# A change to a kernel

A Trainium2 kernel in raw Bass. Each change is traced through the code before it is run; then its result is given, and at the end why.

## The inputs

From the reference program:

~~~python
kernel_name = 'mk_adj_ffn_d4_adj_r2_8b2232'
~~~

The reference program's inputs, by name, type and shape:

~~~text
x: float32 [64, 128, 128]
adj: float32 [64, 128, 128]
L0_gnn_W_rel: float32 [128, 128]
L0_gnn_b_rel: float32 [128]
L0_gnn_W_root: float32 [128, 128]
L0_gnn_ln_gamma: float32 [128]
L0_gnn_ln_beta: float32 [128]
L0_ffn_U_i: float32 [128, 128]
L0_ffn_V_i: float32 [128, 128]
L0_ffn_b_i: float32 [128]
L0_ffn_U_f: float32 [128, 128]
L0_ffn_V_f: float32 [128, 128]
L0_ffn_b_f: float32 [128]
L0_ffn_U_c: float32 [128, 128]
L0_ffn_V_c: float32 [128, 128]
L0_ffn_b_c: float32 [128]
L0_ffn_U_o: float32 [128, 128]
L0_ffn_V_o: float32 [128, 128]
L0_ffn_b_o: float32 [128]
L1_gnn_weight: float32 [256, 128]
L1_gnn_bias: float32 [128]
L1_ffn_Wr: float32 [128, 8]
L1_ffn_br: float32 [8]
L1_ffn_W1: float32 [8, 128, 256]
L1_ffn_b1: float32 [8, 256]
L1_ffn_W2: float32 [8, 256, 128]
L1_ffn_b2: float32 [8, 128]
L1_ffn_gamma: float32 [128]
L1_ffn_beta: float32 [128]
L2_gnn_Wq: float32 [128, 128]
L2_gnn_Wk: float32 [128, 128]
L2_gnn_Wv: float32 [128, 128]
L2_gnn_Wo: float32 [128, 128]
L2_gnn_bo: float32 [128]
L2_ffn_Wr: float32 [128, 8]
L2_ffn_W1s: float32 [128, 512]
L2_ffn_b1s: float32 [512]
L2_ffn_W2s: float32 [512, 128]
L2_ffn_b2s: float32 [128]
L2_ffn_W1p: float32 [8, 128, 512]
L2_ffn_b1p: float32 [8, 512]
L2_ffn_W2p: float32 [8, 512, 128]
L2_ffn_b2p: float32 [8, 128]
L3_gnn_weight: float32 [128, 128]
L3_gnn_bias: float32 [128]
L3_ffn_router_w: float32 [32, 128]
L3_ffn_router_b: float32 [32]
L3_ffn_W1: float32 [32, 128, 32]
L3_ffn_b1: float32 [32, 32]
L3_ffn_W2: float32 [32, 32, 128]
L3_ffn_b2: float32 [32, 128]
~~~

## The kernel

This version passes the check below. Parts that the changes do not touch are left out, as marked.

~~~python
import concourse.bass as bass
from concourse import mybir
from contextlib import ExitStack
FP32 = mybir.dt.float32
INT32 = mybir.dt.int32
UINT32 = mybir.dt.uint32
ALU = mybir.AluOpType
ACT = mybir.ActivationFunctionType
AX = mybir.AxisListType
P = 128
B, T, H = 64, 128, 128
G = 4
NG = B // G
GW = G * T
# ... lines 15 to 17 left out
E1, F1 = 8, 256
C1 = F1 // P
HEADS = 8
HD = H // HEADS
HP = 32
# ... lines 23 to 31 left out
STEPS = 8
def pipelined(eng, n, parts):
    depth = max(lag for lag, _ in parts)
    first = depth + 2 + depth % 2
# ... lines 36 to 47 left out
def in_turn(n, parts):
    depth = max(lag for lag, _ in parts)
    for j in range(n + depth):
        for lag, emit in parts:
            if 0 <= j - lag < n:
                emit(j - lag)
def unrolled(n, parts):
    in_turn(n, [(lag, lambda i, emit=emit: emit(i, i % 2, i // 2)) for lag, emit in parts])
def reused(eng, sem, i, lag, per=1):
    if isinstance(i, int) and i < lag:
        return
    eng.wait_ge(sem, (i - (lag - 1)) * per)
def program(nc, a, out):
    ctx = ExitStack()
    with ctx:
        def sb(name, shape, dt=FP32):
# ... lines 64 to 68 left out
        def lb(name, shape, dt=FP32):
            return layers[0].enter_context(nc.sbuf_tensor(name, shape, dt))
# ... lines 71 to 76 left out
        def sems(phase, names):
            release()
            held.extend(nc.alloc_semaphore(name=f"{phase}_{n}") for n in names.split())
            return type("Signals", (), dict(zip(names.split(), held)))
        X = sb("X", [P, B * H])
        AT = sb("AT", [P, B * T])
        FEAT = sb("FEAT", [P, B * T])
        AUX = sb("AUX", [P, B * T + B])
        EXP = sb("EXP", [P, 6144])
        BANKS = ctx.enter_context(nc.psum_tensor("BANKS", [P, 8, 512], FP32))
        PS = [BANKS[:, k, :] for k in range(8)]
        ident = sb("ident", [P, P])
# ... lines 89 to 92 left out
        STAGE = sb("STAGE", [P, 2, GW])
# ... lines 94 to 96 left out
        STATSB = sb("STATSB", [P, 2, G, 6])
        MVB = sb("MVB", [P, 2, G, 2])
        RSB = sb("RSB", [P, 2, 2, G])
        WA = sb("WA", [P, 2, GW])
        WB = sb("WB", [P, 2, GW])
        WC = sb("WC", [P, 2, GW])
        WD = sb("WD", [P, 2, GW])
        WC2 = sb("WC2", [P, 2, GW])
        WF = sb("WF", [P, 2, GW])
        WE = sb("WE", [P, 2, GW])
        GATES = sb("GATES", [P, 2, B])
        POS = sb("POS", [P, 2, B], INT32)
        def cols(t, i, w=GW, at=0, n=None):
            n = w if n is None else n
            return t[:, i * w + at:i * w + at + n] if isinstance(i, int) else t[:, bass.ds(i * w + at, n)]
        def tile(t, k):
            return t[:, k * T:(k + 1) * T]
# ... lines 114 to 161 left out
            def _(sp):
                weight("rel", [H, H], a["L0_gnn_W_rel"], sp, load0)
                weight("root", [H, H], a["L0_gnn_W_root"], sp, load0)
                weight("g0", [H, 1], column(a["L0_gnn_ln_gamma"]), sp, load0)
                weight("be0", [H, 1], column(a["L0_gnn_ln_beta"]), sp, load0)
                weight("b0", [H, 1], column(a["L0_gnn_b_rel"]), sp, load0)
# ... lines 168 to 175 left out
        with nc.Block() as block:
            @block.sync
            def _(sp):
                def load(i, par, half):
                    reused(sp, s.adjT_ps, i, 2)
                    sin = (s.in0, s.in1)[par]
                    sp.dma_start(STAGE[:, par].rearrange("p (b j) -> p b j", b=G), dgroup(adj_v, i)).then_inc(sin, 16)
                    sp.dma_start(cols(X, i).rearrange("p (b j) -> p b j", b=G), dgroup(x_v, i)).then_inc(sin, 16)
                pipelined(sp, NG, [(0, load)])
            @block.vector
            def _(v):
                def stats(i, par, half):
                    wait_apart(v, (s.in0, s.in1)[par], 32 * half + 32)
                    statistics(v, i, par, STATS, MV, s.raw, s.mv)
                def norm(i, par, half):
# ... lines 191 to 196 left out
                def add(i, par, half):
                    v.wait_ge(s.back, i + 1)
                    v.wait_ge(s.x1, i + 1)
                    v.tensor_tensor(cols(X, i), cols(X, i), PS[4], ALU.add).then_inc(s.x2, 1)
                    wait_apart(v, s.x2, i + 1)
                    statistics(v, i, par, STATSB, MVB, s.raw2, s.mv2)
                def norm2(i, par, half):
                    v.wait_ge(s.rstd2, i + 1)
                    reused(v, s.x_ps, i, 2)
                    normalise(v, i, par, WE, MVB, RSB, 1, s.xn2)
                pipelined(v, NG, [(3, norm2), (1, norm), (0, stats), (2, add)])
            @block.gpsimd
            def _(pool):
                def dev(i, par, half):
# ... lines 211 to 283 left out
        s = sems("rnn", "zero x_even x_odd g i o gt it ot hc ig c ct h w")
# ... lines 285 to 295 left out
        NT = T // STEPS
        with nc.Block() as block:
            @block.sync
            def _(sp):
                for gate in "cio":
                    sp.dma_start(wr["U" + gate][:], a["L0_ffn_U_" + gate]).then_inc(s.w, 16)
                    sp.dma_start(wr["V" + gate][:], a["L0_ffn_V_" + gate]).then_inc(s.w, 16)
                    sp.dma_start(wr["b" + gate][:], column(a["L0_ffn_b_" + gate])).then_inc(s.w, 16)
            @block.gpsimd
            def _(pool):
                pool.memset(HS[:, 0:B], 0.0).then_inc(s.zero, 1)
                pool.memset(cell[:, 1, :], 0.0).then_inc(s.zero, 1)
            @block.tensor
            def _(pe):
                half = STEPS * B // 2
                def inputs(j, par, gate_at, part):
                    gate = "ico"[gate_at]
                    pe.matmul(PS[2 * gate_at + par][:, part * half:(part + 1) * half], wr["U" + gate][:],
                              cols(FEAT, j, STEPS * B, part * half, half), start=(part == 0), stop=False,
                              skip_group_check=True)
# ... lines 316 to 340 stand in the diff
                    for u in range(STEPS):
                        step, sp_ = j * STEPS + u, u % 2
                        for at, (gate, made, done, f) in enumerate((("i", s.i, s.it, ACT.Sigmoid), ("c", s.g, s.gt, ACT.Tanh),
                                                                    ("o", s.o, s.ot, ACT.Sigmoid))):
                            act.wait_ge(made, step + 1)
                            act.activation(gates[:, at, sp_, :], PS[2 * at + par][:, u * B:(u + 1) * B], f,
                                           bias=wr["b" + gate][:]).then_inc(done, 1)
# ... lines 348 to 362 stand in the diff
                        v.wait_ge(s.gt, step + 1)
                        v.wait_ge(s.it, step + 1)
                        v.tensor_tensor(ig[:, q, :], gates[:, 0, q, :], gates[:, 1, q, :], ALU.mult).then_inc(s.ig, 1)
                        v.wait_ge(s.hc, step + 1)
                        v.wait_ge(s.ig, step + 1)
                        v.tensor_tensor(cell[:, q, :], hc[:, q, :], ig[:, q, :], ALU.add).then_inc(s.c, 1)
                        v.wait_ge(s.ot, step + 1)
                        v.wait_ge(s.ct, step + 1)
# ... lines 371 to 381 stand in the diff
        wtop = lb("wtop", [H, H])
        wbot = lb("wbot", [H, H])
# ... lines 384 to 391 stand in the diff
            def _(sp):
                sp.dma_start(wtop[:], a["L1_gnn_weight"][0:H, :]).then_inc(s.w, 16)
                sp.dma_start(wbot[:], a["L1_gnn_weight"][H:2 * H, :]).then_inc(s.w, 16)
                sp.dma_start(b1g[:], column(a["L1_gnn_bias"])).then_inc(s.w, 16)
                def load(i, par, half):
                    reused(sp, s.adjT_ps, i, 2)
                    sp.dma_start(STAGE[:, par].rearrange("p (b j) -> p b j", b=G),
                                 dgroup(adj_v, i)).then_inc((s.in0, s.in1)[par], 16)
                pipelined(sp, NG, [(0, load)])
            @block.gpsimd
            def _(pool):
                def hidden(i, par, half):
                    reused(pool, s.h_ps, i, 2)
                    src = HS_v[:, G * i:G * i + G, :] if isinstance(i, int) else HS_v[:, bass.ds(i * G, G), :]
                    pool.tensor_copy(WF[:, par].rearrange("p (b t) -> p b t", b=G), src).then_inc(s.h, 1)
                def dev(i, par, half):
                    inverse_deviation(pool, i, par, MV, RS, s.mv, s.var, s.rstd)
                def dev2(i, par, half):
                    inverse_deviation(pool, i, par, MVB, RSB, s.mv2, s.var2, s.rstd2)
                pipelined(pool, NG, [(0, hidden), (1, dev), (3, dev2)])
            @block.vector
            def _(v):
                def rows(i, par, half):
                    v.wait_ge((s.in0, s.in1)[par], 16 * half + 16)
                    v.reduce_sum(ROWS[:, par, 0, :], STAGE[:, par].rearrange("p (b j) -> p b j", b=G), AX.X).then_inc(s.sum, 1)
# ... lines 417 to 419 left out
                    v.reciprocal(ROWS[:, par, 0, :], ROWS[:, par, 1, :]).then_inc(s.inv2, 1)
                    v.wait_ge(s.inv2, i + 1)
                    for k in range(G):
                        last = v.tensor_scalar(tile(STAGE[:, par], k), tile(STAGE[:, par], k), ROWS[:, par, 0, k:k + 1],
                                               None, ALU.mult)
                    last.then_inc(s.adjn, 1)
                def add(i, par, half):
                    v.wait_ge(s.h_ps, i + 1)
                    v.tensor_tensor(cols(X, i), cols(X, i), PS[0], ALU.add).then_inc(s.x1, 1)
                    wait_apart(v, s.x1, i + 1)
                    statistics(v, i, par, STATS, MV, s.raw, s.mv)
                def norm(i, par, half):
                    v.wait_ge(s.rstd, i + 1)
                    reused(v, s.x_ps, i, 2)
                    normalise(v, i, par, WA, MV, RS, 1, s.xn)
                def add2(i, par, half):
                    v.wait_ge(s.back, i + 1)
                    v.tensor_tensor(cols(X, i), cols(X, i), PS[5], ALU.add).then_inc(s.x2, 1)
                    wait_apart(v, s.x2, i + 1)
                    statistics(v, i, par, STATSB, MVB, s.raw2, s.mv2)
                def norm2(i, par, half):
# ... lines 441 to 448 stand in the diff
                def hidden(i, par, half):
                    pe.wait_ge(s.h, i + 1)
                    reused(pe, s.x1, i, 1)
                    transpose4(pe, PS[0], WF[:, par], s.h_ps)
                def adjT(i, par, half):
                    pe.wait_ge(s.adjn, i + 1)
                    reused(pe, s.adjT, i, 1)
                    transpose4(pe, PS[1], STAGE[:, par], s.adjT_ps)
                def xT(i, par, half):
                    pe.wait_ge(s.xn, i + 1)
                    reused(pe, s.xT, i, 1)
                    transpose4(pe, PS[2], WA[:, par], s.x_ps)
                def project(i, par, half):
                    pe.wait_ge(s.xT, i + 1)
                    reused(pe, s.xw, i, 1)
                    for k in range(G):
                        last = pe.matmul(tile(PS[3], k), tile(WB[:, par], k), wbot[:], start=True, stop=True)
                    last.then_inc(s.xw_ps, 1)
                def conv(i, par, half):
                    reused(pe, s.relu, i, 1)
                    pe.matmul(PS[4], wtop[:], WB[:, par], start=True, stop=False, skip_group_check=True)
                    pe.wait_ge(s.xw, i + 1)
                    pe.wait_ge(s.adjT, i + 1)
                    for k in range(G):
                        last = pe.matmul(tile(PS[4], k), tile(WC[:, par], k), tile(WC2[:, par], k),
# ... lines 474 to 484 left out
                pipelined(pe, NG, [(3, conv), (2, xT), (0, hidden), (3, back), (2, adjT), (2, project), (4, feat)])
            @block.scalar
            def _(act):
                def adjT(i, par, half):
                    act.wait_ge(s.adjT_ps, i + 1)
                    reused(act, s.conv, i, 2)
                    act.copy(WC2[:, par], PS[1]).then_inc(s.adjT, 1)
                def xT(i, par, half):
                    act.wait_ge(s.x_ps, i + 1)
                    reused(act, s.conv, i, 2)
                    act.copy(WB[:, par], PS[2]).then_inc(s.xT, 1)
                def xw(i, par, half):
                    act.wait_ge(s.xw_ps, i + 1)
                    reused(act, s.conv, i, 2)
                    act.copy(WC[:, par], PS[3]).then_inc(s.xw, 1)
                def relu(i, par, half):
                    act.wait_ge(s.conv, i + 1)
                    reused(act, s.back, i, 2)
                    act.activation(WD[:, par], PS[4], ACT.Relu, bias=b1g[:]).then_inc(s.relu, 1)
                def feat(i, par, half):
                    act.wait_ge(s.y_ps, i + 1)
                    for k in range(G):
                        last = act.activation(cols(FEAT, i, GW, k * T, T), tile(PS[6], k), ACT.Copy,
                                              accum_out=cols(XM, i, G, k, 1))
                    last.then_inc(s.feat, 1)
# ... lines 510 to 516 stand in the diff
        R = lb("R", [B, 18, E1])
        c1 = lb("c1", [B, 6])
        IDXU = lb("IDXU", [B, 8], UINT32)
        IDXF = lb("IDXF", [B, 8])
        DIAG = lb("DIAG", [B, 2, B, 2])
# ... lines 522 to 532 stand in the diff
        with nc.Block() as block:
            @block.sync
            def _(sp):
# ... lines 536 to 552 stand in the diff
                pe.wait_ge(s.wd, 1)
                pe.transpose(PS[2][0:E1, 0:B], R[:, 14, :], ident[0:B, 0:B]).then_inc(s.wdT, 1)
                pe.wait_ge(s.diag2, 1)
# ... lines 556 to 562 stand in the diff
                act.activation(R[:, 2, :], R[:, 0, :], ACT.Exp, bias=c1[:, 0:1], accum_out=c1[:, 1:2]).then_inc(s.e, 1)
                act.wait_ge(s.nm2, 1)
                act.activation(R[:, 8, :], R[:, 6, :], ACT.Exp, bias=c1[:, 2:3], accum_out=c1[:, 3:4]).then_inc(s.e2, 1)
                act.wait_ge(s.d, 1)
# ... lines 567 to 573 stand in the diff
                v.tensor_reduce(c1[:, 0:1], R[:, 0, :], AX.X, ALU.max, negate=True).then_inc(s.nm, 1)
                v.wait_ge(s.e, 1)
                v.reciprocal(R[:, 3, 0:1], c1[:, 1:2]).then_inc(s.rs, 1)
                v.wait_ge(s.rs, 1)
                v.tensor_scalar(R[:, 4, :], R[:, 2, :], R[:, 3, 0:1], None, ALU.mult).then_inc(s.rw, 1)
                v.wait_ge(s.ld, 1)
                v.tensor_scalar(R[:, 5, :], PS[1][0:B, 0:E1], float(T), None, ALU.mult).then_inc(s.l1, 1)
                v.wait_ge(s.l1, 1)
                v.reciprocal(R[:, 7, :], R[:, 5, :]).then_inc(s.l2, 1)
                v.wait_ge(s.l2, 1)
                v.tensor_scalar(R[:, 9, :], R[:, 7, :], CAPACITY, 1.0, ALU.mult, ALU.min).then_inc(s.scl, 1)
                v.wait_ge(s.scl, 1)
                v.tensor_tensor(R[:, 6, :], R[:, 4, :], R[:, 9, :], ALU.mult).then_inc(s.sc, 1)
                v.wait_ge(s.sc, 1)
                v.tensor_reduce(c1[:, 2:3], R[:, 6, :], AX.X, ALU.max, negate=True).then_inc(s.nm2, 1)
                v.wait_ge(s.e2, 1)
                v.reciprocal(R[:, 3, 1:2], c1[:, 3:4]).then_inc(s.rs2, 1)
                v.wait_ge(s.rs2, 1)
                v.tensor_scalar(R[:, 10, :], R[:, 8, :], R[:, 3, 1:2], None, ALU.mult).then_inc(s.rw2, 1)
# ... lines 593 to 596 left out
                v.tensor_tensor(R[:, 11, 0:1], R[:, 12, 1:2], R[:, 12, 0:1], ALU.subtract).then_inc(s.d, 1)
# ... lines 598 to 602 left out
                v.reciprocal(R[:, 13, 0:1], R[:, 11, 2:3]).then_inc(s.w1, 1)
                v.wait_ge(s.w1, 1)
                v.tensor_tensor(R[:, 13, 1:2], R[:, 13, 0:1], R[:, 11, 1:2], ALU.mult).then_inc(s.w2, 1)
                v.wait_ge(s.w2, 1)
                v.wait_ge(s.idf, 1)
                v.tensor_scalar(R[:, 15, :], iota8[0:B, :], IDXF[:, 0:1], R[:, 13, 0:1], ALU.is_equal, ALU.mult).then_inc(s.wd1, 1)
                v.tensor_scalar(R[:, 16, :], iota8[0:B, :], IDXF[:, 1:2], R[:, 13, 1:2], ALU.is_equal, ALU.mult).then_inc(s.wd2, 1)
                v.wait_ge(s.wd1, 1)
                v.wait_ge(s.wd2, 1)
                v.tensor_tensor(R[:, 14, :], R[:, 15, :], R[:, 16, :], ALU.add).then_inc(s.wd, 1)
                for k in range(2):
                    v.tensor_scalar(DIAG[:, 0, :, k], ident[0:B, 0:B], R[:, 13, k:k + 1], None, ALU.mult).then_inc(s.diag, 1)
                    last = v.tensor_scalar(DIAG[:, 1, :, k], ident[0:B, 0:B], IDXF[:, k:k + 1], None, ALU.mult)
                last.then_inc(s.diag2, 1)
                v.wait_ge(s.wdT, 1)
                v.tensor_copy(WDT[:], PS[2][0:E1, 0:B]).then_inc(s.wdTs, 1)
# ... lines 619 to 730 stand in the diff
        WkP = lb("WkP", [P, HEADS, HP])
        WvT = lb("WvT", [P, H])
        WoP = lb("WoP", [P, NC, H])
        bo_b = lb("bo_b", [P, H])
        VAL = AUX
        with nc.Block() as block:
            @block.sync
            def _(sp):
                sp.wait_ge(s.zero, 3)
# ... lines 740 to 743 left out
                sp.dma_start(bo_b[:], a["L2_gnn_bo"].partition_broadcast(P)).then_inc(s.w, 16)
# ... lines 745 to 750 left out
            def _(pool):
                pool.memset(WqP[:], 0.0).then_inc(s.zero, 1)
                pool.memset(WkP[:], 0.0).then_inc(s.zero, 1)
                pool.memset(WoP[:], 0.0).then_inc(s.zero, 1)
                def dev(i, par, half):
                    inverse_deviation(pool, i, par, MV, RS, s.mv, s.var, s.rstd)
                def keep(i, par, half):
                    pool.wait_ge(s.xT, i + 1)
                    pool.tensor_copy(cols(FEAT, i), WB[:, par]).then_inc(s.keep, 1)
                    pool.wait_ge(s.xn, i + 1)
                    x = cols(X, i).rearrange("p (b h) -> p b h", b=G)
                    pool.tensor_tensor(x, x, bo_b[:].unsqueeze(1).to_broadcast([P, G, H]), ALU.add).then_inc(s.x1, 1)
# ... lines 763 to 765 left out
            def _(v):
                def stats(i, par, half):
                    statistics(v, i, par, STATS, MV, s.raw, s.mv)
                def norm(i, par, half):
                    v.wait_ge(s.rstd, i + 1)
                    reused(v, s.x_ps, i, 2)
                    normalise(v, i, par, WA, MV, RS, 1, s.xn)
# ... lines 773 to 807 left out
        NEGMAX = lb("NEGMAX", [P, 2, HEADS])
        with nc.Block() as block:
# ... lines 810 to 819 left out
            def _(pe):
# ... lines 821 to 827 left out
                def scores(i, par, half):
                    pe.wait_ge(s.qk, i + 1)
                    reused(pe, s.ex, i, 1, 2)
                    for j in range(HC):
                        rows = slice(HP * j, HP * (j + 1))
# ... lines 833 to 871 left out
            def _(act):
# ... lines 873 to 876 left out
                def exps(i, par, half):
                    reused(act, s.pT, i, 2, 2)
                    for k in range(2):
                        act.wait_ge(s.top, 2 * i + k + 1)
                        for n in range(4):
                            j, c = 2 * k + n // 2, n % 2
                            last = act.activation(tile(EXS[:, par], 4 * k + n), tile(PS[j], c), ACT.Exp,
                                                  bias=NEGMAX[:, par, 4 * k + n:4 * k + n + 1])
# ... lines 885 to 909 left out
                def add(i, par, half):
                    v.wait_ge(s.y, i + 1)
                    v.tensor_tensor(cols(X, i, H), cols(X, i, H), PS[4][:, 0:H], ALU.add).then_inc(s.x1, 1)
# ... lines 913 to 922 left out
        OH = lb("OH", [P, NG, G, 2, E2])
# ... lines 924 to 947 left out
        with nc.Block() as block:
# ... lines 949 to 965 left out
            def _(pool):
# ... lines 967 to 971 left out
                def dev(i):
                    inverse_deviation(pool, i, i % 2, MV, RS, s.mv, s.var, s.rstd)
# ... lines 974 to 983 left out
            def _(pe):
# ... lines 985 to 994 left out
                def up(i):
# ... lines 996 to 1002 left out
                def down(i):
# ... lines 1004 to 1028 left out
            def _(act):
# ... lines 1030 to 1034 left out
                def gelu(i):
# ... lines 1036 to 1038 left out
                    for c in range(C2):
                        act.wait_ge(s.h_ps, i * C2 + c + 1)
                        act.activation(HSH[:, i % 2, c * GW:(c + 1) * GW], PS[2 + c % 2], ACT.Gelu,
                                       bias=b1_2[:, c:c + 1]).then_inc(s.gelu, 1)
# ... lines 1043 to 1047 left out
            def _(v):
                def stats(i):
                    statistics(v, i, i % 2, STATS, MV, s.raw, s.mv)
                def norm(i):
                    v.wait_ge(s.rstd, i + 1)
                    normalise(v, i, 0, cols(FEAT, i).rearrange("p (o n) -> p o n", o=1), MV[:, i % 2:i % 2 + 1],
                              RS[:, i % 2:i % 2 + 1], 1, s.xn)
# ... lines 1055 to 1095 left out
                def add(i):
                    v.wait_ge(s.y, i + 1)
                    v.tensor_tensor(cols(X, i), cols(X, i), PS[4 + i % 2], ALU.add).then_inc(s.add, 1)
# ... lines 1099 to 1117 left out
        BT = room(4096, C2 * NT2).rearrange("p (c t) -> p c t", c=C2)
# ... lines 1119 to 1129 left out
        with nc.Block() as block:
            @block.gpsimd
            def _(pool):
# ... lines 1133 to 1138 left out
                def first(t):
                    e = pool.value_load(EOFI[0:1, t:t + 1], min_val=0, max_val=E2 - 1)
                    reused(pool, s.h_ps, t, 3)
                    pool.tensor_copy(W1R[:, t % 3, :], W1_2[:, bass.ds(e, 1), :].rearrange("p a f -> p (a f)")).then_inc(s.w1, 1)
# ... lines 1143 to 1146 left out
            def _(sp):
                def load(t):
                    r = sp.value_load(ROWI[0:1, t:t + 1], min_val=0, max_val=ROWS2 - P)
                    reused(sp, s.t_ps, t, R_IN)
                    sp.dma_start(XI[:, t % R_IN, :], sent2[bass.ds(r, P), :]).then_inc(s_in[t % R_IN], 16)
# ... lines 1152 to 1164 left out
            def _(pe):
# ... lines 1166 to 1171 left out
                def turn(t):
                    pe.wait_ge(s_in[t % R_IN], 16 * (t // R_IN + 1))
                    reused(pe, s.xT, t, 2)
                    pe.transpose(PS[t % 2][:, 0:P], XI[:, t % R_IN, :], ident[:]).then_inc(s.t_ps, 1)
                def up(t):
# ... lines 1177 to 1183 left out
                def down(t):
# ... lines 1185 to 1196 left out
            def _(act):
                def gelu(t):
                    act.wait_ge(s.h_ps, t + 1)
                    reused(act, s.y_ps, t, R_H)
                    for c in range(C2):
                        last = act.activation(tile(HR[:, t % R_H], c), tile(PS[2 + t % 2], c), ACT.Gelu,
                                              bias=BT[:, c, t:t + 1])
# ... lines 1204 to 1207 left out
            def _(v):
# ... lines 1209 to 1258 left out
                def places():
# ... lines 1260 to 1263 left out
                    rows = OH[:].rearrange("p i g n e -> p (i g n) e")
# ... lines 1265 to 1280 left out
        w3 = lb("w3", [H, H])
# ... lines 1282 to 1293 left out
        with nc.Block() as block:
            @block.sync
            def _(sp):
                sp.dma_start(w3[:], a["L3_gnn_weight"]).then_inc(s.w, 16)
                sp.dma_start(b3g[:], column(a["L3_gnn_bias"])).then_inc(s.w, 16)
                sp.dma_start(rw3[:], a["L3_ffn_router_w_T"]).then_inc(s.w, 16)
                sp.dma_start(rb3[:], a["L3_ffn_router_b"].partition_broadcast(P)).then_inc(s.w, 16)
                sp.dma_start(b2_3[:], a["L3_ffn_b2"]).then_inc(s.w, 16)
            @block.gpsimd
            def _(pool):
# ... lines 1304 to 1313 left out
                def dev(i, par, half):
                    inverse_deviation(pool, i, par, MV, RS, s.mv, s.var, s.rstd)
# ... lines 1316 to 1388 left out
            def _(v):
# ... lines 1390 to 1399 left out
                def stats(i, par, half):
                    statistics(v, i, par, STATS, MV, s.raw, s.mv)
                def norm(i, par, half):
                    v.wait_ge(s.rstd, i + 1)
                    reused(v, s.x_ps, i, 2)
                    normalise(v, i, par, WA, MV, RS, 1, s.xn)
                def add(i, par, half):
                    v.wait_ge(s.back, i + 1)
                    v.tensor_tensor(cols(X, i), cols(X, i), PS[3], ALU.add).then_inc(s.x1, 1)
                    wait_apart(v, s.x1, i + 1)
                    statistics(v, i, par, STATSB, MVB, s.raw2, s.mv2)
                def norm2(i, par, half):
                    v.wait_ge(s.rstd2, i + 1)
                    reused(v, s.f_ps, i, 2)
                    normalise(v, i, par, WE, MVB, RSB, 1, s.xn2)
# ... lines 1415 to 1449 left out
        with nc.Block() as block:
            @block.sync
            def _(sp):
                sp.dma_start(W1_3.rearrange("p c (e f) -> p (c e) f", e=EC3), a["L3_ffn_W1"].rearrange("e d f -> d e f")
                             ).then_inc(s.w, 16)
                sp.dma_start(W2_3, a["L3_ffn_W2"].rearrange("(c e) f d -> (e f) c d", c=C3)).then_inc(s.w, 16)
                sp.dma_start(GATE, a["L3_ffn_b1"].rearrange("e f -> (e f)").partition_broadcast(E3)).then_inc(s.gb, 16)
            @block.gpsimd
            def _(pool):
                pool.wait_ge(s.gb, 16)
                pool.affine_select(out=GATE, in_=GATE, compare_op=ALU.is_ge, fill=NONE, base=0, pattern=[[1, HID]],
                                   channel_multiplier=-F3).then_inc(s.g1, 1)
                pool.wait_ge(s.g1, 1)
                pool.affine_select(out=GATE, in_=GATE, compare_op=ALU.is_ge, fill=NONE, base=F3 - 1, pattern=[[-1, HID]],
                                   channel_multiplier=F3).then_inc(s.g2, 1)
            @block.tensor
            def _(pe):
                def up(i, c):
                    u = i * C3 + c
                    reused(pe, s.h, u, 4) if isinstance(i, int) else pe.wait_ge(s.h, u - 3)
                    bank = PS[c % 4]
                    pe.matmul(bank, W1_3[:, c, :], cols(FEAT, i), start=True, stop=False)
                    pe.matmul(bank, GATE[:, c * P:(c + 1) * P], cols(HOT_T, i), start=False, stop=True).then_inc(s.h_ps, 1)
                def down(i, c, par):
# ... lines 1474 to 1498 left out
            def _(act):
                def hidden(i, c):
                    u = i * C3 + c
                    act.wait_ge(s.h_ps, u + 1)
                    reused(act, s.hid, u, 4) if isinstance(i, int) else act.wait_ge(s.hid, u - 3)
# ... lines 1504 to 1509 left out
                def result(i, par):
                    act.wait_ge(s.hid, (i + 1) * C3)
                    reused(act, s.back, i, 2)
                    act.activation(WD[:, par], PS[4 + par], ACT.Relu).then_inc(s.y, 1)
                act.wait_ge(s.w, 32)
                pipelined(act, NG, [(0, group)])
                result(NG - 1, (NG - 1) % 2)
            @block.vector
            def _(v):
                def add(i, par, half):
                    v.wait_ge(s.back, i + 1)
                    v.tensor_tensor(cols(X, i), cols(X, i), PS[6], ALU.add).then_inc(s.x1, 1)
                pipelined(v, NG, [(0, add)])
        s = sems("out", "stored")
        out_v = out.rearrange("(g b) t h -> g t b h", b=G)
        with nc.Block() as block:
            @block.sync
            def _(sp):
                for g in range(0, NG, 4):
                    sp.dma_start(out.rearrange("b t h -> t b h")[:, G * g:G * (g + 4), :],
                                 X[:, g * GW:(g + 4) * GW].rearrange("p (b h) -> p b h", h=H)).then_inc(s.stored, 16)
                sp.wait_ge(s.stored, 16 * (NG // 4))
        release()
        layer()
def kernel(**inputs):
    import numpy as np
    import concourse.bacc as bacc
    from concourse.bass_utils import run_bass_kernel_spmd
    nc = bacc.Bacc("TRN2", target_bir_lowering=False, num_devices=1)
    arrays, aps = {}, {}
    for name, value in inputs.items():
# ... lines 1541 to 1549 stand in the diff
        aps[f"L2_gnn_{name}_T"] = nc.dram_tensor(f"in_L2_gnn_{name}_T", wt.shape, FP32, kind="ExternalInput").ap()
    for name, shape in (("L2_ffn_b1s", (C2, P)), ("L3_ffn_router_w", (E3, H))):
        wt = np.ascontiguousarray(np.asarray(inputs[name]).reshape(shape).T)
        arrays[f"in_{name}_T"] = wt
        aps[f"{name}_T"] = nc.dram_tensor(f"in_{name}_T", wt.shape, FP32, kind="ExternalInput").ap()
    out = nc.dram_tensor("out_x", (B, T, H), FP32, kind="ExternalOutput").ap()
    program(nc, aps, out)
    return run_bass_kernel_spmd(nc, [arrays], core_ids=[0]).results[0]["out_x"]
~~~

## The check

Each version is built for the chip and then run in the instruction-level simulator with its race detector on. The run must end, and the outputs must be finite and agree with the reference within bounds. A version can fail by a data race, a semaphore race, a deadlock, NaN or inf, wrong values, a read of memory that it has not written, or a refusal by the build. The simulator fills memory that was never written with NaN and refuses most reads of bytes that still belong to an earlier tile.

## Change 1, to the kernel above

~~~diff
--- before.py
+++ after.py
@@ -316,25 +316,21 @@
                 def turn(j, par, prefetch):
                     for u in range(STEPS):
                         step = j * STEPS + u
-                        pe.wait_ge(s.h if not (isinstance(j, int) and step == 0) else s.zero,
-                                   step if not (isinstance(j, int) and step == 0) else 2)
+                        pe.wait_ge(s.h if step else s.zero, step if step else 2)
                         for gate_at, (gate, sem) in enumerate(zip("ico", (s.i, s.g, s.o))):
                             pe.matmul(PS[2 * gate_at + par][:, u * B:(u + 1) * B], wr["V" + gate][:],
                                       cols(HS, j, STEPS * B, u * B, B), start=False, stop=True,
                                       skip_group_check=True).then_inc(sem, 1)
                         if prefetch and u < 6:
                             inputs(j + 1, 1 - par, u // 2, u % 2)
+                        for _ in range(2 if prefetch and u < 6 else 3):
+                            pe.matmul(PS[7][:, 0:half], ident[:], cols(FEAT, j, STEPS * B, 0, half), start=True, stop=True)
                 pe.wait_ge(s.w, 9 * 16)
                 for gate_at in range(3):
                     for part in range(2):
                         inputs(0, 0, gate_at, part)
-                turn(0, 0, True)
-                turn(1, 1, True)
-                with pe.Fori(1, NT // 2 - 1) as pair:
-                    turn(2 * pair, 0, True)
-                    turn(2 * pair + 1, 1, True)
-                turn(NT - 2, 0, True)
-                turn(NT - 1, 1, False)
+                for j in range(NT):
+                    turn(j, j % 2, j < NT - 1)
             @block.scalar
             def _(act):
                 def turn(j, par):
@@ -348,15 +344,14 @@
                         act.wait_ge(s.c, step + 1)
                         act.activation(tanhc[:, sp_, :], cell[:, sp_, :], ACT.Tanh).then_inc(s.ct, 1)
                 act.wait_ge(s.w, 9 * 16)
-                with act.Fori(0, NT // 2) as pair:
-                    turn(2 * pair, 0)
-                    turn(2 * pair + 1, 1)
+                for j in range(NT):
+                    turn(j, j % 2)
             @block.vector
             def _(v):
                 def turn(j, par):
                     for u in range(STEPS):
                         step, q = j * STEPS + u, u % 2
-                        if not (isinstance(j, int) and step == 0):
+                        if step:
                             v.wait_ge(s.h, step)
                         v.tensor_tensor(hc[:, q, :], cols(HS, j, STEPS * B, u * B, B), cell[:, 1 - q, :],
                                         ALU.mult).then_inc(s.hc, 1)
@@ -371,11 +366,8 @@
                         v.tensor_tensor(cols(HS, j, STEPS * B, (u + 1) * B, B), gates[:, 2, q, :], tanhc[:, q, :],
                                         ALU.mult).then_inc(s.h, 1)
                 v.wait_ge(s.zero, 2)
-                turn(0, 0)
-                turn(1, 1)
-                with v.Fori(1, NT // 2) as pair:
-                    turn(2 * pair, 0)
-                    turn(2 * pair + 1, 1)
+                for j in range(NT):
+                    turn(j, j % 2)
         layer()
         s = sems("l1", "w in0 in1 sum inv inv2 adjn adjT_ps adjT h h_ps x1 raw mv var rstd xn x_ps xT xw_ps xw conv relu back x2 "
                        "raw2 mv2 var2 rstd2 xn2 y_ps feat")
@@ -384,8 +376,6 @@
         b1g = lb("b1g", [H, 1])
         ROWS = lb("ROWS", [P, 2, 2, G])
         XM = lb("XM", [P, B])
-        MEAN4 = lb("MEAN4", [P, B])
-        RSTD4 = lb("RSTD4", [P, B])
         HS_v = HS[:, B:].rearrange("p (t b) -> p b t", b=B)
         with nc.Block() as block:
             @block.sync
@@ -441,8 +431,6 @@
                     v.wait_ge(s.rstd2, i + 1)
                     reused(v, s.y_ps, i, 2)
                     normalise(v, i, par, WE, MVB, RSB, 1, s.xn2)
-                    v.tensor_copy(cols(MEAN4, i, G), MVB[:, par, :, 0])
-                    v.tensor_copy(cols(RSTD4, i, G), RSB[:, par, 1, :])
                 pipelined(v, NG, [(4, norm2), (2, norm), (1, add), (3, add2), (1, rows)])
             @block.tensor
             def _(pe):
@@ -510,7 +498,7 @@
                 act.wait_ge(s.w, 3 * 16)
                 pipelined(act, NG, [(3, relu), (2, xT), (2, adjT), (2, xw), (4, feat)])
         s = sems("route", "w br lg m nm e sm rs rw ld l1 l2 scl sc m2 nm2 e2 sm2 rs2 rw2 top idx d ed den w1 w2 idf "
-                          "eq diag diag2 bc wb ib ibi wd1 wd2 wd wdT wdTs bm bms row iota scratch rows")
+                          "eq diag diag2 bc wb ib ibi wd1 wd2 wd wdT wdTs bm bms oneh b1 pidx")
         wr1 = lb("wr1", [H, E1])
         br1 = lb("br1", [B, E1])
         b2_1 = lb("b2_1", [E1, H])
@@ -522,11 +510,13 @@
         WBC = lb("WBC", [P, B * 2])
         EIDX = lb("EIDX", [1, B * 2], INT32)
         WDT = lb("WDT", [E1, B])
-        B2M = lb("B2M", [B, H])
-        scratch = nc.dram_tensor("scratch_b2", (B, H), FP32, kind="Internal").ap()
-        W1_1 = EXP[:, 0:E1 * F1].rearrange("p (e f) -> p e f", e=E1)
-        W2_1 = EXP[:, E1 * F1:2 * E1 * F1].rearrange("p (c d) -> p c d", d=H)
-        b1_1 = lb("b1_1", [P, E1 * C1])
+        BM = lb("BM", [H, B])
+        RW0 = lb("RW0", [P, B])
+        ONEH1 = lb("ONEH1", [E1, 2 * B])
+        PIDX1 = lb("PIDX1", [P, 1])
+        BT1 = lb("BT1", [P, C1, 2 * B])
+        W2_1 = EXP[:, 0:E1 * F1].rearrange("p (c d) -> p c d", d=H)
+        b1_1 = lb("b1_1", [E1, F1])
         gam = lb("gam", [P, H])
         bet = lb("bet", [P, H])
         load_e1 = ctx.enter_context(nc.semaphore("load_e1"))
@@ -536,17 +526,17 @@
                 sp.dma_start(wr1[:], a["L1_ffn_Wr"]).then_inc(s.w, 16)
                 sp.dma_start(br1[:], a["L1_ffn_br"].partition_broadcast(B)).then_inc(s.w, 16)
                 sp.dma_start(b2_1[:], a["L1_ffn_b2"]).then_inc(s.w, 16)
-                sp.dma_start(W1_1, a["L1_ffn_W1"].rearrange("e d f -> d e f")).then_inc(load_e1, 16)
+                sp.dma_start(b1_1[:], a["L1_ffn_b1"]).then_inc(s.w, 16)
                 sp.dma_start(W2_1, a["L1_ffn_W2"].rearrange("e (c p) d -> p (e c) d", p=P)).then_inc(load_e1, 16)
-                sp.dma_start(b1_1[:], a["L1_ffn_b1_T"]).then_inc(load_e1, 16)
                 sp.dma_start(gam[:], a["L1_ffn_gamma"].partition_broadcast(P)).then_inc(load_e1, 16)
                 sp.dma_start(bet[:], a["L1_ffn_beta"].partition_broadcast(P)).then_inc(load_e1, 16)
-                sp.wait_ge(s.bms, 1)
-                sp.dma_start(scratch, B2M[:]).then_inc(s.scratch, 16)
-                sp.wait_ge(s.scratch, 16)
+            @block.gpsimd
+            def _(pool):
+                pool.iota(PIDX1[:], [[0, 1]], base=0, channel_multiplier=1, allow_small_or_imprecise_dtypes=True
+                          ).then_inc(s.pidx, 1)
             @block.tensor
             def _(pe):
-                pe.wait_ge(s.w, 3 * 16)
+                pe.wait_ge(s.w, 4 * 16)
                 pe.matmul(PS[0][0:B, 0:E1], XM[:], wr1[:], start=True, stop=True).then_inc(s.lg, 1)
                 pe.wait_ge(s.rw, 1)
                 pe.matmul(PS[1][0:B, 0:E1], ones[0:B, 0:B], R[:, 4, :], start=True, stop=True).then_inc(s.ld, 1)
@@ -556,7 +546,11 @@
                 pe.matmul(PS[3][:, 0:4 * B], ones[0:B, :], DIAG[:].rearrange("p a b k -> p (a b k)"),
                           start=True, stop=True).then_inc(s.bc, 1)
                 pe.wait_ge(s.wdTs, 1)
-                pe.matmul(PS[4][0:B, 0:H], WDT[:], b2_1[:], start=True, stop=True).then_inc(s.bm, 1)
+                pe.matmul(PS[4][:, 0:B], b2_1[:], WDT[:], start=True, stop=True).then_inc(s.bm, 1)
+                pe.wait_ge(s.oneh, 1)
+                for c in range(C1):
+                    last = pe.matmul(PS[5][:, c * 2 * B:(c + 1) * 2 * B], b1_1[:, c * P:(c + 1) * P], ONEH1[:], start=True, stop=True)
+                last.then_inc(s.b1, 1)
             @block.scalar
             def _(act):
                 act.wait_ge(s.nm, 1)
@@ -567,7 +561,7 @@
                 act.activation(R[:, 11, 1:2], R[:, 11, 0:1], ACT.Exp).then_inc(s.ed, 1)
             @block.vector
             def _(v):
-                v.wait_ge(s.w, 3 * 16)
+                v.wait_ge(s.w, 4 * 16)
                 v.wait_ge(s.lg, 1)
                 v.scalar_tensor_tensor(R[:, 0, :], PS[0][0:B, 0:E1], 1.0 / T, br1[:], ALU.mult, ALU.add).then_inc(s.m, 1)
                 v.wait_ge(s.m, 1)
@@ -619,112 +613,112 @@
                 v.wait_ge(s.bc, 1)
                 v.tensor_copy(WBC[:], PS[3][:, 0:2 * B]).then_inc(s.wb, 1)
                 v.tensor_copy(EIDX[:], PS[3][0:1, 2 * B:4 * B]).then_inc(s.ib, 1)
+                v.wait_ge(s.pidx, 1)
+                v.tensor_scalar(ONEH1[:], PS[3][0:E1, 2 * B:4 * B], PIDX1[0:E1, 0:1], None, ALU.is_equal).then_inc(s.oneh, 1)
+                v.wait_ge(s.wb, 1)
+                v.reciprocal(RW0[:], WBC[:].rearrange("p (b k) -> p b k", k=2)[:, :, 0])
                 v.wait_ge(s.bm, 1)
-                v.tensor_copy(B2M[:], PS[4][0:B, 0:H]).then_inc(s.bms, 1)
-        s = sems("ex1", "rows0 rows1 w1 w2 h_ps gelu y_ps xn xb z raw mv var rstd n1 n2 n3 x1")
-        W1S = EXP[:, 2 * E1 * F1:2 * E1 * F1 + 4 * F1].rearrange("p (a f) -> p a f", a=2)
-        W2S = EXP[:, 2 * E1 * F1 + 4 * F1:2 * E1 * F1 + 8 * F1].rearrange("p (a f) -> p a f", a=2)
-        B1S = lb("B1S", [P, 2, 2 * C1])
-        HB = WF
-        B2R = STAGE
-        XN1, XB1, Z1, ZN1, ZM1, ZO1 = (WA, WB, WC, WD, WE, WC2)
-        row_v = scratch.rearrange("(g b) h -> g (b h)", b=G)
+                v.tensor_copy(BM[:], PS[4][:, 0:B])
+                v.wait_ge(s.b1, 1)
+                v.tensor_copy(BT1[:].rearrange("p c n -> p (c n)"), PS[5][:, 0:C1 * 2 * B]).then_inc(s.bms, 1)
+        s = sems("ex1", "w0 w1 w2 w3 h_ps gelu y_ps fb bet m1 z raw mv var rstd n x1")
+        R_W1 = 4
+        s_w = (s.w0, s.w1, s.w2, s.w3)
+        W1S = EXP[:, E1 * F1:E1 * F1 + R_W1 * 2 * F1].rearrange("p (a k f) -> p a k f", a=R_W1, k=2)
+        HB, FB, M1, D1 = WF, WA, WB, WD
+        Z1 = WC[:].rearrange("p a n -> p (a n)")[:, 0:4 * H].rearrange("p (a n) -> p a n", a=4)
+        W2f = W2_1.rearrange("p c d -> p (c d)")
         with nc.Block() as block:
             @block.sync
             def _(sp):
-                def rows(i, par, half):
-                    reused(sp, s.xb, i, 2)
-                    src = scratch[i:i + 1, :] if isinstance(i, int) else scratch[bass.ds(i, 1), :]
-                    sp.dma_start(B2R[:, par, 0:H], src.rearrange("o h -> (o h)").partition_broadcast(P)).then_inc(
-                        (s.rows0, s.rows1)[par], 16)
-                pipelined(sp, B, [(0, rows)])
+                def load(i):
+                    reused(sp, s.h_ps, i, R_W1)
+                    for k in range(2):
+                        e = sp.value_load(EIDX[:, 2 * i + k:2 * i + k + 1], min_val=0, max_val=E1 - 1)
+                        sp.dma_start(W1S[:, i % R_W1, k, :], a["L1_ffn_W1"][bass.ds(e, 1)].rearrange("o d f -> (o d) f")
+                                     ).then_inc(s_w[i % R_W1], 16)
+                in_turn(B, [(0, load)])
             @block.gpsimd
             def _(pool):
-                def first(i, par, half):
-                    reused(pool, s.gelu, i, 2)
-                    for k in range(2):
-                        e = pool.value_load(cols(EIDX, i, 2, k, 1), min_val=0, max_val=E1 - 1)
-                        pool.tensor_copy(W1S[:, par, k * F1:(k + 1) * F1],
-                                         W1_1[:, bass.ds(e, 1), :].rearrange("p a f -> p (a f)"))
-                        last = pool.tensor_copy(B1S[:, par, k * C1:(k + 1) * C1], b1_1[:, bass.ds(e * C1, C1)])
-                    last.then_inc(s.w1, 1)
-                def bias(i, par, half):
-                    pool.wait_ge(s.xn, i + 1)
-                    pool.wait_ge((s.rows0, s.rows1)[par], 16 * half + 16)
-                    reused(pool, s.z, i, 2)
-                    pool.tensor_tensor(XB1[:, par, 0:H], XN1[:, par, 0:H], B2R[:, par, 0:H], ALU.add).then_inc(s.xb, 1)
-                def dev(i, par, half):
+                def biased(i):
+                    reused(pool, s.y_ps, i, 2)
+                    pool.tensor_scalar(FB[:, i % 2, 0:T], cols(FEAT, i, T), BM[:, i:i + 1], RW0[:, i:i + 1], ALU.add, ALU.mult
+                                       ).then_inc(s.fb, 1)
+                def beta(i):
+                    if i % G == 0:
+                        x = cols(X, i // G).rearrange("p (b h) -> p b h", b=G)
+                        pool.tensor_tensor(x, x, bet[:].unsqueeze(1).to_broadcast([P, G, H]), ALU.add).then_inc(s.bet, 1)
+                def dev(i):
+                    par = i % 2
                     pool.wait_ge(s.mv, i + 1)
                     pool.tensor_tensor(RSB[:, par, 0, 0:1], MVB[:, par, 0, 1:2], epsilon[:, 0:1], ALU.add).then_inc(s.var, 1)
                     pool.wait_ge(s.var, i + 1)
                     pool.tensor_tensor(RSB[:, par, 1, 0:1], RSB[:, par, 0, 0:1], mhalf[:, 0:1], ALU.pow).then_inc(s.rstd, 1)
-                def gamma(i, par, half):
-                    pool.wait_ge(s.n1, i + 1)
-                    pool.tensor_tensor(ZM1[:, par, 0:H], ZN1[:, par, 0:H], gam[:], ALU.mult).then_inc(s.n2, 1)
-                    pool.wait_ge(s.n2, i + 1)
-                    reused(pool, s.x1, i, 2)
-                    pool.tensor_tensor(ZO1[:, par, 0:H], ZM1[:, par, 0:H], bet[:], ALU.add).then_inc(s.n3, 1)
-                pool.wait_ge(load_e1, 5 * 16)
-                pipelined(pool, B, [(0, first), (1, bias), (2, dev), (3, gamma)])
+                pool.wait_ge(load_e1, 3 * 16)
+                in_turn(B, [(1, biased), (3, dev), (0, beta)])
             @block.tensor
             def _(pe):
-                def up(i, par, half):
-                    pe.wait_ge(s.w1, i + 1)
+                def up(i):
+                    pe.wait_ge(s_w[i % R_W1], 32 * (i // R_W1 + 1))
                     reused(pe, s.gelu, i, 2)
-                    for k in range(2 * C1):
-                        last = pe.matmul(tile(PS[par], k), W1S[:, par, k * P:(k + 1) * P], cols(FEAT, i, T),
-                                         start=True, stop=True)
+                    for k in range(2):
+                        for c in range(C1):
+                            last = pe.matmul(tile(PS[i % 2], k * C1 + c), W1S[:, i % R_W1, k, c * P:(c + 1) * P], cols(FEAT, i, T),
+                                             start=True, stop=True)
                     last.then_inc(s.h_ps, 1)
-                def down(i, par, half):
+                def down(i):
+                    bank = PS[2 + i % 2]
+                    reused(pe, s.z, i, 2)
+                    pe.wait_ge(s.fb, i + 1)
+                    pe.matmul(tile(bank, 0), FB[:, i % 2, 0:T], ident[:], start=True, stop=False)
                     pe.wait_ge(s.gelu, i + 1)
-                    pe.wait_ge(s.w2, i + 1)
-                    reused(pe, s.z, i, 2)
-                    for k in range(2 * C1):
-                        last = pe.matmul(PS[2 + par][:, 0:H], tile(HB[:, par], k), W2S[:, par, k * H:(k + 1) * H],
-                                         start=(k == 0), stop=(k == 2 * C1 - 1))
+                    for k in range(2):
+                        e = pe.value_load(EIDX[:, 2 * i + k:2 * i + k + 1], min_val=0, max_val=E1 - 1)
+                        for c in range(C1):
+                            last = pe.matmul(tile(bank, k), tile(HB[:, i % 2], k * C1 + c), W2f[:, bass.ds(e * F1 + c * H, H)],
+                                             start=(k == 1 and c == 0), stop=(c == C1 - 1))
                     last.then_inc(s.y_ps, 1)
-                pipelined(pe, B, [(1, up), (2, down)])
+                pe.wait_ge(load_e1, 3 * 16)
+                in_turn(B, [(0, up), (1, down)])
             @block.scalar
             def _(act):
-                def gelu(i, par, half):
+                def gelu(i):
                     act.wait_ge(s.h_ps, i + 1)
                     reused(act, s.y_ps, i, 2)
-                    for k in range(2 * C1):
-                        last = act.activation(tile(HB[:, par], k), tile(PS[par], k), ACT.Gelu, bias=B1S[:, par, k:k + 1])
+                    for k in range(2):
+                        for c in range(C1):
+                            last = act.activation(tile(HB[:, i % 2], k * C1 + c), tile(PS[i % 2], k * C1 + c), ACT.Gelu,
+                                                  bias=BT1[:, c, 2 * i + k:2 * i + k + 1])
                     last.then_inc(s.gelu, 1)
-                pipelined(act, B, [(1, gelu)])
+                def first(i):
+                    act.wait_ge(s.y_ps, i + 1)
+                    reused(act, s.z, i, 2)
+                    act.activation(M1[:, i % 2, 0:H], tile(PS[2 + i % 2], 0), ACT.Copy, scale=WBC[:, 2 * i:2 * i + 1]).then_inc(s.m1, 1)
+                in_turn(B, [(0, gelu), (1, first)])
             @block.vector
             def _(v):
-                def second(i, par, half):
-                    reused(v, s.y_ps, i, 2)
-                    for k in range(2):
-                        e = v.value_load(cols(EIDX, i, 2, k, 1), min_val=0, max_val=E1 - 1)
-                        last = v.tensor_scalar(W2S[:, par, k * F1:(k + 1) * F1],
-                                               W2_1.rearrange("p c d -> p (c d)")[:, bass.ds(e * F1, F1)],
-                                               cols(WBC, i, 2, k, 1), None, ALU.mult)
-                    last.then_inc(s.w2, 1)
-                def norm(i, par, half):
-                    reused(v, s.xb, i, 2)
-                    v.tensor_scalar(XN1[:, par, 0:H], cols(X, i, H), cols(MEAN4, i, 1), cols(RSTD4, i, 1),
-                                    ALU.subtract, ALU.mult).then_inc(s.xn, 1)
-                def add(i, par, half):
-                    v.wait_ge(s.y_ps, i + 1)
-                    v.wait_ge(s.xb, i + 1)
-                    v.tensor_tensor(Z1[:, par, 0:H], PS[2 + par][:, 0:H], XB1[:, par, 0:H], ALU.add).then_inc(s.z, 1)
+                def mix(i):
+                    par, bank = i % 2, PS[2 + i % 2]
+                    v.wait_ge(s.m1, i + 1)
+                    v.scalar_tensor_tensor(Z1[:, i % 4, :], tile(bank, 1), WBC[:, 2 * i + 1:2 * i + 2], M1[:, par, 0:H], ALU.mult, ALU.add
+                                           ).then_inc(s.z, 1)
+                def stats(i):
                     v.wait_ge(s.z, i + 1)
-                    v.bn_stats(STATSB[:, par, 0, :], Z1[:, par, 0:H]).then_inc(s.raw, 1)
+                    v.bn_stats(STATSB[:, i % 2, 0, :], Z1[:, i % 4, :]).then_inc(s.raw, 1)
+                def aggr(i):
                     wait_apart(v, s.raw, i + 1)
-                    v.bn_aggr(MVB[:, par, 0, :], STATSB[:, par, 0, :]).then_inc(s.mv, 1)
-                def norm2(i, par, half):
+                    v.bn_aggr(MVB[:, i % 2, 0, :], STATSB[:, i % 2, 0, :]).then_inc(s.mv, 1)
+                def norm(i):
+                    v.scalar_tensor_tensor(D1[:, i % 2, 0:H], Z1[:, i % 4, :], MVB[:, i % 2, 0, 0:1], gam[:], ALU.subtract, ALU.mult
+                                           ).then_inc(s.n, 1)
+                def residual(i):
                     v.wait_ge(s.rstd, i + 1)
-                    reused(v, s.n2, i, 2)
-                    v.tensor_scalar(ZN1[:, par, 0:H], Z1[:, par, 0:H], MVB[:, par, 0, 0:1], RSB[:, par, 1, 0:1],
-                                    ALU.subtract, ALU.mult).then_inc(s.n1, 1)
-                def residual(i, par, half):
-                    v.wait_ge(s.n3, i + 1)
-                    v.tensor_tensor(cols(X, i, H), cols(X, i, H), ZO1[:, par, 0:H], ALU.add).then_inc(s.x1, 1)
-                v.wait_ge(load_e1, 5 * 16)
-                pipelined(v, B, [(1, norm), (3, norm2), (4, residual), (1, second), (2, add)])
+                    v.wait_ge(s.n, i + 1)
+                    v.wait_ge(s.bet, i // G + 1)
+                    v.scalar_tensor_tensor(cols(X, i, H), D1[:, i % 2, 0:H], RSB[:, i % 2, 1, 0:1], cols(X, i, H), ALU.mult, ALU.add
+                                           ).then_inc(s.x1, 1)
+                v.wait_ge(load_e1, 3 * 16)
+                in_turn(B, [(2, aggr), (1, mix), (3, norm), (3, residual), (1, stats)])
         layer()
         s = sems("l2a", "w zero raw mv var rstd xn x_ps xT keep v_ps v x1 scaled")
         WqP = lb("WqP", [P, HEADS, HP])
@@ -1541,9 +1535,6 @@
         v = np.ascontiguousarray(value)
         arrays["in_" + name] = v
         aps[name] = nc.dram_tensor("in_" + name, v.shape, mybir.dt.from_np(v.dtype), kind="ExternalInput").ap()
-    b1 = np.ascontiguousarray(np.asarray(inputs["L1_ffn_b1"]).reshape(E1 * C1, P).T)
-    arrays["in_L1_ffn_b1_T"] = b1
-    aps["L1_ffn_b1_T"] = nc.dram_tensor("in_L1_ffn_b1_T", b1.shape, FP32, kind="ExternalInput").ap()
     for name in ("Wq", "Wk", "Wv", "Wo"):
         wt = np.ascontiguousarray(np.asarray(inputs["L2_gnn_" + name]).T)
         arrays[f"in_L2_gnn_{name}_T"] = wt
~~~

### Trace

1. The hunks in order.
- RNN tensor: `turn` unrolled over j=0..15, and filler matmuls into PS[7][:, 0:256] from `ident` and FEAT.
- RNN scalar and vector: loops unrolled.
- l1: MEAN4/RSTD4 and their two copies removed.
- route semaphores: `row iota scratch rows` become `oneh b1 pidx`.
- route buffers: BM, RW0, ONEH1, PIDX1, BT1 added; b1_1 becomes [8,256]; W2_1 moves to EXP[0:2048].
- route work: a fourth `s.w` load, `load_e1` down to 3 DMAs, an iota, PS[4] now [H,B], and PS[5] for gathered biases.
- ex1: rewritten with a four-slot W1 ring, banks 0-3, Z1 in four slots of WC, `in_turn` everywhere.
- host: L1_ffn_b1_T removed.

2. RNN waits. Step 0 waits `s.zero` 2; step 1 waits `s.h` 1; step 127 (j=15, u=7) waits 127. The last h write is at columns 15*512+8*64=8192, width 64, ending at 8256, the span of B*T+B. Prefetch runs for j<15 with parity 1-par, as before. Does a filler hit a live bank? Gates use 2*gate_at+par = 0..5; the filler uses bank 7, each `start=True, stop=True`, with no reader in the printed lines. FEAT has no visible writer in this phase, and matmuls complete in order. Lines 285-295 are left out. No fault appears.

3. Removed l1 copies: the only readers were the old ex1 `norm`, also removed. Old `scratch`, B2M, B1S, W1_1 and XB1 have no surviving printed use. Visible local space grows by about 2 KiB. The large persistent buffers are four of about 32 KiB, EXP 24 KiB and eight work tiles of 4 KiB, about 184 KiB against roughly 208 usable. The total cannot be formed exactly from the print, but the growth is small.

4. Route counts. `s.w` gets wr1, br1, b2_1, b1_1 = 64, and both waiters ask 64. `load_e1` gets W2_1, gam, bet = 48, and all three waiters ask `3 * 16`. Could the route's mutual waits cycle? PE does bc, waits wdTs, issues bm, waits oneh. DVE posts wdTs, waits bc, makes WBC, EIDX, waits pidx, posts oneh, and only then waits bm and b1. No cycle.

5. Route values. PS[3][0:8, 128:256] holds the index of (b,k) on every row, since `ones[0:B, :]` multiplies DIAG in (a b k) order. Compared with PIDX1 it gives ONEH1[e, 2b+k]. Then b1_1[:, c*128:..] (K=8, M=128) by ONEH1 gives b1[e, c*128+f] in PS[5], columns c*128..; the copy fills BT1[P,2,128]. Each starts and stops alone, so the bit clearing by the second harms no accumulation. BM = b2_1.T @ WDT = [H,B]. RW0 reads WBC after `v.wait_ge(s.wb, 1)`. Can w0 be near zero? d is second minus first, and the weight is a reciprocal of a denominator with exp(d); lines 598-602 are left out, but the form gives at least one half. BM and RW0 carry no increment; they are consumed in a later Block, as the old MEAN4 was.

6. W1 ring. load(0..3) are free; load(4) waits h_ps 1, that is up(0) done; load(63) waits 60. Each slot semaphore receives 32 per use; up(4) waits 64, and load(4) could only start after up(0), which needed the full 32. So early completions of a later round cannot stand in for this one. EXP use: 2048 + 4*2*256 = 4096 of 6144, disjoint from W2_1.

7. PSUM flags in `down`. The FB matmul starts tile 0 and sets its bits; k=0, c=0 and c=1 add and the latter stops. Then k=1, c=0 has start and clears the bank's bits, when tile 0 is already complete; c=1 adds to tile 1. Data of tile 0 survives, because the Trainium skill's PSUM page says only bits are cleared. The offset e*256+c*128 reaches at most 1920, width 128, ending at 2048. This agrees with `p (e c) d`.

8. Mathematics: tile 0 = (xn+b2)/w0 + y0, scaled by w0 in `first`; `mix` adds w1*y1. FB by ident turns [h,t] into [t,h]. That equals the old w0*y0+w1*y1+xn+b2. The output is X + bet + (z-mean)*gam*rstd, the old form.

9. Bank sharing. ACT `first(i)` and DVE `mix(i)` both read bank 2+i%2. mix waits `s.m1` i+1, so ACT has finished. down(i) waits z >= i-1, so mix(i-2) and thus first(i-2) are over. up(i) waits gelu >= i-1 before rewriting bank i%2. HB is guarded by y_ps >= i-1 in gelu, FB likewise in biased, M1 by z in first. No collision remains.

10. Does `norm(i)` read MVB without a wait? DVE order at j is aggr(j-2), mix(j-1), norm(j-3), residual(j-3), stats(j-1). For norm(0) at j=3: aggr(1) just before waits raw 2, from stats(1), issued after aggr(0) on the strict FIFO engine. For norm(30) at j=33: aggr(31) waits raw 32, stats(31), issued after aggr(30). For norm(63) at j=66 no aggr or mix remains. But residual(62) at j=65 waited `s.n` 63, from norm(62), issued after aggr(63). So the producer is complete there too.

11. Other reuse. aggr(i) rewrites MVB after residual(i-2) waited rstd i-1, so dev(i-2) has read it. dev(i) waits mv i+1, behind residual(i-2) in DVE order, so RSB is free. mix(i) at j=i+1 overwrites Z1 of i-4, read by norm at j=i-1. D1 of i-2 was read at j=i+1, before norm(i) at i+3. X: residual(3) needs bet 1, residual(4) needs bet 2; beta(4) comes at Pool j=4. Groups are disjoint.

12. Deadlock over the queues. Pool j=3: biased(2) waits y_ps 1, then dev(0) waits mv 1. DVE aggr(0) at j=2 follows mix(0), which needs down(0), needing fb(0) from Pool j=1. Middle: down(i) needs mix(i-2) and fb(i); fb(i) sits behind dev(i-3), which needs aggr(i-3) at DVE j=i-1, behind residual(i-5), needing dev(i-5) already earlier on Pool. gelu(i+1) before first(i) needs up(i+1), issued before down(i), and y_ps i. Every chain goes back to smaller i. At the tail the lags drain.

13. Operand rules: Pool touches SBUF only; mix has one PSUM tensor; PSUM writes are fp32 matmuls. Copy with a pointer scale fits ACTIVATE's scale operand, which the ScalarE page allows per partition. `pe.value_load` with a dynamic moving operand is the least familiar form; the Trainium skill does not say anything against it.

14. No fault was found. The riskiest new access is norm(63)'s read of MVB, closed by `v.wait_ge(s.n, i + 1)` in residual(62). Residual doubt lies in builder checks for the PE register load and in omitted lines. The forecast is a pass.

Verdict before the run: it passes the check (chance of passing: 83 in 100).

### Result

The version passed the check. It also gave the right result on a Trainium2 chip.

## Why change 1 passed

A near version failed with a data race:

~~~text
RaceCondition: Single-core race (core 0)
READ(WC) without proper synchronization with prior op WRITE(WC) which is DVE instruction #1559, but this READ is only synchronized with DVE instructions through #1557.
Prior Instruction I-12580 : DVE TensorScalarPtr wait:S[ex1_m1]>=3 out=[dt.float32@WC_set:[[1024, 128], [1, 128]]] in=[dt.float32@BANKS_set+1152:[[4096, 128], [1, 128]], dt.float32@WBC_set+5:[[128, 128], [1, 1]], dt.float32@WB_set:[[1024, 128], [1, 128]]] op0=AluOpType.mult reverse0=False op1=AluOpType.add reverse1=False apply_transpose=False is_tensor_scalar_addr=False is_scalar_tensor_tensor=True is_tensor_tensor_scan=False negate_second_output=False  update:S[ex1_z]++1
[cut]
~~~

From that version to this one:

~~~diff
--- before.py
+++ after.py
@@ -626,5 +626,6 @@
         s_w = (s.w0, s.w1, s.w2, s.w3)
         W1S = EXP[:, E1 * F1:E1 * F1 + R_W1 * 2 * F1].rearrange("p (a k f) -> p a k f", a=R_W1, k=2)
-        HB, FB, M1, Z1, D1 = WF, WA, WB, WC, WD
+        HB, FB, M1, D1 = WF, WA, WB, WD
+        Z1 = WC[:].rearrange("p a n -> p (a n)")[:, 0:4 * H].rearrange("p (a n) -> p a n", a=4)
         W2f = W2_1.rearrange("p c d -> p (c d)")
         with nc.Block() as block:
@@ -700,14 +701,14 @@
                     par, bank = i % 2, PS[2 + i % 2]
                     v.wait_ge(s.m1, i + 1)
-                    v.scalar_tensor_tensor(Z1[:, par, 0:H], tile(bank, 1), WBC[:, 2 * i + 1:2 * i + 2], M1[:, par, 0:H], ALU.mult, ALU.add
+                    v.scalar_tensor_tensor(Z1[:, i % 4, :], tile(bank, 1), WBC[:, 2 * i + 1:2 * i + 2], M1[:, par, 0:H], ALU.mult, ALU.add
                                            ).then_inc(s.z, 1)
                 def stats(i):
                     v.wait_ge(s.z, i + 1)
-                    v.bn_stats(STATSB[:, i % 2, 0, :], Z1[:, i % 2, 0:H]).then_inc(s.raw, 1)
+                    v.bn_stats(STATSB[:, i % 2, 0, :], Z1[:, i % 4, :]).then_inc(s.raw, 1)
                 def aggr(i):
                     wait_apart(v, s.raw, i + 1)
                     v.bn_aggr(MVB[:, i % 2, 0, :], STATSB[:, i % 2, 0, :]).then_inc(s.mv, 1)
                 def norm(i):
-                    v.scalar_tensor_tensor(D1[:, i % 2, 0:H], Z1[:, i % 2, 0:H], MVB[:, i % 2, 0, 0:1], gam[:], ALU.subtract, ALU.mult
+                    v.scalar_tensor_tensor(D1[:, i % 2, 0:H], Z1[:, i % 4, :], MVB[:, i % 2, 0, 0:1], gam[:], ALU.subtract, ALU.mult
                                            ).then_inc(s.n, 1)
                 def residual(i):
~~~

The easiest place to break is the life of `Z1` between `mix` and `norm`. At trip j the Vector queue runs aggr(j-2), mix(j-1), norm(j-3), residual(j-3), stats(j-1). At j=3 that puts mix(2) before norm(0).

In the near version both used slot 0 through `Z1[:, par, 0:H]` and `Z1[:, i % 2, 0:H]`. The message's prior write fits mix(2): `wait:S[ex1_m1]>=3`, WBC offset 5 = 2*2+1, bank 2 tile 1 at 1024+128, output at WC offset 0. The cut READ is likely norm(0). Nothing between them waits for z 3; stats(2), which does, comes later. Even in strict order norm(0) would take item 2's values.

Here `Z1[:, i % 4, :]` puts mix(2) in slot 2, and norm(0) reads slot 0. Its write is covered by `v.wait_ge(s.z, i + 1)` in stats(0) at j=1. Slot 0 is next written by mix(4) at j=5. By then residual(0) at j=3 has waited for norm(0) with `v.wait_ge(s.n, i + 1)`. Four slots of 128 fill 512 of the 1024 elements of WC.

The rule that a same-engine read after write needs a wait comes from the Vector engine skill page and the message; the slot distance comes from the code.

The trace in hindsight. Step 11 closes the decisive place: mix(i) at j=i+1 overwrites Z1 of item i-4, read by norm at j=i-1. It names the overwrite but not the `s.z` wait in stats that orders the write before norm's read. Step 14 ranked MVB as the riskiest access, while the near run failed on WC; the MVB chain of step 10 also recounts correctly. The result settles the doubt of step 13: the build accepts `pe.value_load` and the register-held moving operand, and the chip run gave the right result. Steps 2 and 5 leaned on left-out lines (285-295 and 598-602), and step 3 could not form the full space total.

To carry over. When a software-pipelined queue issues a later item's writer before an earlier item's last reader, count the trips between them against the number of slots, and find the semaphore wait that orders the reader after its own writer.
